# A change to a kernel

A Trainium2 kernel in raw Bass. Each change is traced through the code before it is run; then its result is given, and at the end why.

## The inputs

From the reference program:

~~~python
kernel_name = 'mk_gnn_resnorm_d4_gnn_r8_17ee26'
~~~

The reference program's inputs, by name, type and shape:

~~~text
x: float32 [6250, 64]
src: int32 [200000]
dst: int32 [200000]
edge_attr_32: float32 [200000, 32]
edge_attr_4: float32 [200000, 4]
edge_type_33: int32 [200000]
edge_type_64: int32 [200000]
L0_gnn_w1: float32 [32, 32]
L0_gnn_b1: float32 [32]
L0_gnn_w2: float32 [32, 1024]
L0_gnn_b2: float32 [1024]
L1_gnn_weight: float32 [8, 64, 64]
L1_gnn_w_comp: float32 [64, 8]
L1_gnn_loop_weight: float32 [64, 64]
L1_gnn_bias: float32 [64]
L2_gnn_weight: float32 [64, 64]
L2_gnn_bias: float32 [64]
L3_gnn_relation_emb: float32 [32, 64]
~~~

## The kernel

This version passes the check below. Parts that the changes do not touch are left out, as marked.

~~~python
from contextlib import ExitStack
import concourse.bass as bass
from concourse import mybir
ALU = mybir.AluOpType
ACT = mybir.ActivationFunctionType
F32 = mybir.dt.float32
I32 = mybir.dt.int32
U32 = mybir.dt.uint32
BF16 = mybir.dt.bfloat16
AX = mybir.AxisListType.X
P = 128
N, D, E = 6250, 64, 200000
# ... lines 13 to 15 left out
EP = 125
ET = E // EP
GS = 2 * P
BG = 8
BT = 2 * BG
NG = -(-(E + NC * (GS - 1)) // GS)
NB = -(-NG // BG)
NB += NB % 2
NG = NB * BG
NT = NG * 2
SLOTS = NG * GS
MUL, HID, SH, NBAS, NREL1 = 16, 32, 4, 8, 64
NREL3 = 32
HP = 3 * HID
RA = HP + 16
R_SH, R_SRC, R_LANE, R_COEF = HP, HP + 4, HP + 5, HP + 8
RB = 4
# ... lines 33 to 40 left out
CBITS = (NC - 1).bit_length()
PACK = 24 // CBITS
SEED = 2
class Chain:
    def __init__(self, eng, sem):
        self.eng, self.sem, self.n = eng, sem, 0
    def step(self, ins):
        self.n += 1
        ins.then_inc(self.sem, 1)
    def sync(self):
        self.eng.wait_ge(self.sem, self.n)
    def do(self, ins):
        self.step(ins)
        self.sync()
# ... lines 55 to 57 left out
def hold(eng, turn, sem, val):
    eng.wait_ge(sem, val)
    eng.sem_inc(turn, 1)
def alloc(nc, ctx):
    def sb(name, shape, dt=F32):
        return ctx.enter_context(nc.sbuf_tensor(name, shape, dt))
    def ps(name, shape, dt=F32):
        return ctx.enter_context(nc.psum_tensor(name, shape, dt))
    def sem(name):
        return ctx.enter_context(nc.semaphore(name))
    return sb, ps, sem
def rank_phase(nc, g, x, src, dst, rec_a, rec_b):
    with ExitStack() as ctx:
        sb, ps, sem = alloc(nc, ctx)
# ... lines 72 to 76 left out
        ones = g["ones_et"]
# ... lines 78 to 91 left out
        iota_done = sem("iota_done")
        fill_done = sem("fill_done")
        loaded = sem("loaded")
        x_zeroed = sem("x_zeroed")
        filled = sem("filled")
        chain_s = sem("rank_chain")
        counted = sem("counted")
        totals = sem("totals")
        grouped = sem("grouped")
        placed = sem("placed")
        compared = sem("compared")
        mapped = sem("mapped")
        block = ctx.enter_context(nc.Block())
        @block.gpsimd
        def _(pool):
            imprecise = dict(allow_small_or_imprecise_dtypes=True)
            pool.iota(g["row"][:, :], [[1, P]], base=0, channel_multiplier=0, **imprecise).then_inc(iota_done, 1)
            pool.iota(g["lane"][:, :], [[1, 1]], base=0, channel_multiplier=1, **imprecise).then_inc(iota_done, 1)
            pool.iota(gidx[:, :], [[1, NG]], base=0, channel_multiplier=0, **imprecise).then_inc(iota_done, 1)
            f = fill[:, :].rearrange("p (n r) -> p n r", r=RA)
            pool.memset(f[:, :, 0:R_LANE], 0.0).then_inc(fill_done, 1)
            pool.memset(f[:, :, R_LANE:R_LANE + 1], -1.0).then_inc(fill_done, 1)
            pool.memset(f[:, :, R_LANE + 1:RA], 0.0).then_inc(fill_done, 1)
# ... lines 115 to 118 left out
        def _(sp):
            for k, a in enumerate((dst, src)):
                sp.dma_start(raw[k][:, :], a).then_inc(loaded, 16)
            sp.wait_ge(x_zeroed, 1)
            full = (NC - 1) * P
            sp.dma_start(g["x"][:, 0:NC - 1, :], x[0:full, :].rearrange("(c p) d -> p c d", p=P)).then_inc(loaded, 16)
            sp.dma_start(g["x"][0:LAST, NC - 1, :], x[full:N, :]).then_inc(loaded, 16)
# ... lines 126 to 130 left out
            with sp.Fori(0, m_a) as m:
                sp.dma_start(ra[:, bass.ds(m, 1), :], fill[:, :]).then_inc(filled, 16)
            with sp.Fori(0, m_b) as m:
                sp.dma_start(rb[:, bass.ds(m, 1), :], fill_b[:, :]).then_inc(filled, 16)
            sp.wait_ge(filled, 16 * (m_a + m_b))
            sp.wait_ge(loaded, 64)
        @block.tensor
        def _(pe):
            pe.wait_ge(counted, 1)
            pe.matmul(p_small[0:NC, 0:1], count[:, :], g["ones"][0:EP, 0:1], start=True, stop=True).then_inc(totals, 1)
            pe.wait_ge(grouped, 1)
            pe.matmul(p_small[0:NC, 1:2], g["tri_in"][0:NC, 0:NC], gcol[:, 0:1], start=True, stop=True).then_inc(placed, 1)
            pe.matmul(p_offs[0:EP, 0:NC], g256[:, 0:EP], g["tri"][0:NC, 0:NC], start=True, stop=False)
            pe.matmul(p_offs[0:EP, 0:NC], g["tri"][0:EP, 0:EP], count[:, :], start=False, stop=True).then_inc(placed, 1)
            pe.wait_ge(compared, 1)
            for h in range(2):
                pe.matmul(p_map[:, h, 0:NG // 2], g["ones"][0:NC, 0:1], cmp[:, h * (NG // 2):(h + 1) * (NG // 2)],
                          start=True, stop=True).then_inc(mapped, 1)
        @block.vector
        def _(dve):
# ... lines 151 to 158 left out
            dve.wait_ge(loaded, 64)
# ... lines 160 to 172 left out
                    ch.do(dve.tensor_scalar(mask[:, :], high[:, :], g["row"][0:EP, bass.ds(c, 1)], 0.0, ALU.is_equal, ALU.add,
                                            accum_out=count[:, bass.ds(c, 1)]))
# ... lines 175 to 180 left out
                ch.do(dve.tensor_scalar(g256[:, :], g["ones"][0:NC, :], gcol[:, 0:1], float(GS), ALU.mult, ALU.mult))
# ... lines 182 to 197 left out
                ch.do(dve.scalar_tensor_tensor(out=g["map"][k][:, :], in0=four[:, :, 1], scalar=float(2 ** CBITS),
                                               in1=four[:, :, 0], op0=ALU.mult, op1=ALU.add))
                ch.restart()
                with dve.Fori(0, NC) as c:
                    ch.do(dve.tensor_scalar(mask[:, :], high[:, :], g["row"][0:EP, bass.ds(c, 1)], None, ALU.is_equal))
# ... lines 203 to 206 left out
def stage_phase(nc, g, type33, stage_b):
    with ExitStack() as ctx:
        sb, _, sem = alloc(nc, ctx)
# ... lines 210 to 212 left out
        staged = sb("staged_b", [EP, ET, RB])
        loaded, chain_s, packed, stored = (sem("st_" + n) for n in ("loaded", "chain", "packed", "stored"))
        block = ctx.enter_context(nc.Block())
        @block.sync
        def _(sp):
            sp.dma_start(t33[:, :], type33).then_inc(loaded, 16)
            sp.wait_ge(packed, 1)
            sp.dma_start(stage_b[:, :, :], staged[:, :, :]).then_inc(stored, 16)
            sp.wait_ge(stored, 16)
        @block.vector
        def _(dve):
# ... lines 224 to 227 left out
            dve.wait_ge(loaded, 16)
            ch.do(dve.tensor_scalar(rel[:, :], t33[:, :], -1.0, None, ALU.add))
            ch.do(dve.tensor_scalar(neg[:, :], rel[:, :], 0.0, float(NREL3), ALU.is_lt, ALU.mult))
            ch.do(dve.tensor_tensor(staged[:, :, 2], rel[:, :], neg[:, :], ALU.add))
            dve.sem_inc(packed, 1)
def scatter_phase(nc, g, ea_t, ea4, type64, w1, b1, w_comp, rec_a):
    with ExitStack() as ctx:
        sb, ps, sem = alloc(nc, ctx)
        C = 16
        NBLK = ET // C
        W = C * EP
        K_ONE = NREL1 + HID
        K_ALL = K_ONE + 1
        M_ALL = HID + NBAS
        w_all = sb("w_all", [K_ALL, M_ALL])
        zeros = sb("zeros", [P, P], BF16)
        scrap = sb("scrap", [1, 2, HID])
        kinds = [sb(f"kinds{q}", [K_ALL, W]) for q in range(2)]
        t64 = [sb(f"t64_{q}", [NREL1, W], I32) for q in range(2)]
        rec = [sb(f"rec{q}", [EP, C, RA]) for q in range(2)]
        hid = [sb(f"hid{q}", [EP, C, HID]) for q in range(2)]
        rest = sb("hid_rest", [EP, C, HID])
# ... lines 250 to 255 left out
        mask, run, order = sb("s_mask", [EP, ET]), sb("s_run", [EP, ET]), sb("s_order", [EP, ET])
        count, offs = sb("s_count", [EP, NC + 1]), sb("s_offs", [EP, NC + 1])
        gi, gcol = sb("s_gi", [NC, 2], I32), sb("s_gcol", [NC, 2])
        g256, cmp, maps = sb("s_g256", [NC, P]), sb("s_cmp", [NC, NG]), sb("s_maps", [1, NG])
        p_mix = ps("s_mix", [P, 512])
        MAP0 = 64
        counted, totals, grouped, placed, compared, mapped, kept_map = (
            sem("s_" + n) for n in ("counted", "totals", "grouped", "placed", "compared", "mapped", "kept_map"))
        loaded = sem("s_loaded")
        w_zeroed = sem("s_w_zeroed")
        in_loaded = [sem(f"in_loaded{q}") for q in range(2)]
        sh_loaded = [sem(f"sh_loaded{q}") for q in range(2)]
        sent = [sem(f"sent{q}") for q in range(2)]
        ready = sem("s_ready")
        chain_s = sem("s_chain")
        typed = sem("typed")
        hots = sem("hots")
# ... lines 273 to 276 left out
        turn = sem("s_turn")
        block = ctx.enter_context(nc.Block())
        @block.sync
        def _(sp):
            sp.wait_ge(w_zeroed, 1)
            sp.dma_start(w_all[0:NREL1, HID:M_ALL], w_comp).then_inc(loaded, 16)
            sp.dma_start(w_all[NREL1:K_ONE, 0:HID], w1).then_inc(loaded, 16)
            sp.dma_start(w_all[K_ONE:K_ALL, 0:HID], b1).then_inc(loaded, 16)
            with sp.Fori(0, NBLK // 2) as it:
                for q in range(2):
# ... lines 287 to 291 left out
                    sp.dma_start(rec[q][:, :, R_SH:R_SH + SH], ea4[:, bass.ds(b * C, C), :]).then_inc(sh_loaded[q], 16)
        @block.gpsimd
        def _(pool):
            for q in range(2):
                pool.dma_start(scrap[:, q, :], b1).then_inc(sent[q], 16)
            with pool.Fori(0, NBLK // 2) as it:
                for q in range(2):
# ... lines 299 to 302 left out
                    for j in range(C):
                        pool.indirect_dma_start(rec_a[:, :], bass.IndirectOffsetOnAxis(ap=slot[q][:, j:j + 1], axis=0),
                                                rec[q][:, j, :], None).then_inc(sent[q], 16)
# ... lines 306 to 308 left out
        def _(pe):
            pe.wait_ge(ready, 1)
            pe.wait_ge(loaded, 48)
            for k in range(2):
                pe.matmul(p_deg[k][:, 0:NC], zeros[:, :], zeros[:, 0:NC], start=True, stop=False, skip_group_check=True)
            pe.sem_inc(edges_done, SEED)
            pe.sem_inc(deg_done, 1)
            def blocks(it):
                for q in range(2):
# ... lines 318 to 321 left out
                    for j in range(C):
                        ins = pe.matmul(p_all[q][0:EP, j // 8, (j % 8) * M_ALL:(j % 8 + 1) * M_ALL], kinds[q][:, j * EP:(j + 1) * EP],
                                        w_all[:, :], start=True, stop=True)
                    ins.then_inc(edges_done, 1)
                    hold(pe, turn, hots, b + 1)
                    for k in range(2):
                        for j in range(C):
                            ins = pe.matmul(p_deg[k][:, 0:NC], ohl[:, k, j, :], ohh[:, k, j, :], start=False,
                                            stop=False, skip_group_check=True)
                    ins.then_inc(deg_done, 1)
# ... lines 332 to 365 left out
        def _(dve):
# ... lines 367 to 370 left out
            ch.step(dve.tensor_copy(p_row[:, 0:P], g["row"][:, :]))
# ... lines 372 to 377 left out
            lane3 = p_row[0:EP, 0:P].unsqueeze(1).broadcast_to([EP, C, P])
# ... lines 379 to 381 left out
                ch.do(dve.tensor_scalar(mask[:, :], high[:, :], g["row"][0:EP, bass.ds(c, 1)], 0.0, ALU.is_equal, ALU.add,
                                        accum_out=count[:, bass.ds(c, 1)]))
            def order_node(c):
                ch.do(dve.tensor_scalar(mask[:, :], high[:, :], g["row"][0:EP, bass.ds(c, 1)], None, ALU.is_equal))
# ... lines 386 to 395 left out
                ch.do(dve.tensor_scalar(g256[:, :], g["ones"][0:NC, :], gcol[:, 0:1], float(GS), ALU.mult, ALU.mult))
# ... lines 397 to 412 left out
                ch.do(dve.scalar_tensor_tensor(out=g["map"][1][:, :], in0=four[:, :, 1], scalar=float(2 ** CBITS),
                                               in1=four[:, :, 0], op0=ALU.mult, op1=ALU.add))
# ... lines 415 to 456 left out
def shared(g, names):
    for n in names:
        if n not in g["sems"]:
            g["sems"][n] = g["top"].enter_context(g["nc"].semaphore(n))
    return [g["sems"][n] for n in names]
def clear_shared(nc, sems):
# ... lines 463 to 467 left out
def bc(ap, shape):
    return ap.broadcast_to(shape)
# ... lines 470 to 474 left out
def norm_phase(nc, g, upd, scale, table, tag, bias=None, relu=False):
    with ExitStack() as ctx:
        sb, ps, sem = alloc(nc, ctx)
# ... lines 478 to 480 left out
        both = shared(g, ("n_chain", "var_done", "root_done", "x_done"))
# ... lines 482 to 516 left out
def times_phase(nc, g, src, weight, width, dst, tag, w=None):
    with ExitStack() as ctx:
        sb, ps, sem = alloc(nc, ctx)
        K = 7
        stage = sb("stage" + tag, [P, K, D])
        turned = sb("turned" + tag, [D, 8, P])
        w = sb("w" + tag, [D, width]) if w is None else w
        p_turn = ps("p_turn" + tag, [D, 8, P])
        p_out = ps("p_out" + tag, [P, 512])
        loaded = sem("t_loaded" + tag)
        both = shared(g, ("staged", "turn_done", "copied", "out_done", "kept", "t_turn"))
        staged, turn_done, copied, out_done, kept, turn = both
# ... lines 529 to 531 left out
        def _(sp):
            if weight is not None:
                sp.dma_start(w[:, :], weight).then_inc(loaded, 16)
            else:
                sp.sem_inc(loaded, 16)
            sp.wait_ge(loaded, 16)
        @block.vector
        def _(dve):
            dve.sem_inc(kept, 1)
            with dve.Fori(0, NC // K) as i:
                hold(dve, turn, kept, i + 1)
                dve.tensor_copy(stage[:, :, :], src[:, bass.ds(i * K, K), 0:D]).then_inc(staged, 1)
                hold(dve, turn, out_done, i + 1)
                dve.tensor_copy(dst[:, bass.ds(i * K, K), 0:width],
                                p_out[:, 0:K * width].rearrange("p (k d) -> p k d", d=width)).then_inc(kept, 1)
        @block.tensor
        def _(pe):
            pe.wait_ge(loaded, 16)
            with pe.Fori(0, NC // K) as i:
                hold(pe, turn, staged, i + 1)
                for k in range(K):
                    ins = pe.transpose(p_turn[:, k, :], stage[:, k, :], g["ident"][:, :])
                ins.then_inc(turn_done, 1)
                hold(pe, turn, copied, i + 1)
                for k in range(K):
                    ins = pe.matmul(p_out[:, k * width:(k + 1) * width], turned[:, k, :], w[:, :], start=True, stop=True)
                ins.then_inc(out_done, 1)
        @block.scalar
        def _(act):
            with act.Fori(0, NC // K) as i:
                hold(act, turn, turn_done, i + 1)
                act.activation(turned[:, 0:K, :], p_turn[:, 0:K, :], ACT.Copy).then_inc(copied, 1)
# ... lines 564 to 569 left out
def chunks(eng, gmap, word):
    v = eng.value_load(gmap[0:1, bass.ds(word, 1)], min_val=0, max_val=2 ** (CBITS * PACK) - 1)
    regs = [eng.to_reg((v >> (CBITS * f)) & (2 ** CBITS - 1)) for f in range(PACK)]
    return [eng.bass.s_assert_within(eng.snap(r), 0, NC - 1,
                                     skip_runtime_bounds_check_because="the map's entries are made with a minimum with NC - 1")
            for r in regs]
def add_groups(dve, ch, chunk, acc, part):
    for k, c in enumerate(chunk):
        at = acc[:, bass.ds(c, 1), :]
        ch.do(dve.tensor_tensor(at, at, part(k), ALU.add))
def product_phase(nc, g, x, w2, b2, rec_a, stage_b, rec_b, acc):
    with ExitStack() as ctx:
        sb, ps, sem = alloc(nc, ctx)
        COLS = 4 * MUL * MUL
        KH = HID + 1
        SB = ET // BT
        w2s, w_rest = sb("w2s", [KH, COLS]), sb("w_rest", [KH, COLS])
        w_part = [sb(f"w_part{k}", [KH, COLS], BF16) for k in range(3)]
        w_stack = [sb(f"w_stack{k}", [3 * KH, COLS], BF16) for k in range(2)]
        K3 = 3 * HID
        ident_b = sb("l0_ident_b", [P, P], BF16)
        rec = [sb(f"l0_rec{q}", [P, BT, RA]) for q in range(2)]
        idx = [sb(f"l0_idx{q}", [P, BT], U32) for q in range(2)]
        rcb = [sb(f"l0_rcb{q}", [EP, BT, RB]) for q in range(2)]
        hot = [sb(f"l0_hot{q}", [P, BT, P]) for q in range(2)]
        xg = [sb(f"l0_xg{q}", [P, BT, D]) for q in range(2)]
        feat = [sb(f"feat{q}", [P, BT, 6, MUL]) for q in range(2)]
        vec = sb("vec", [P, BT, 3 * MUL])
# ... lines 598 to 604 stand in the diff
        loaded, rec_in = sem("l0_loaded"), [sem(f"rec_in{q}") for q in range(2)]
        gathered = [sem(f"l0_gathered{q}") for q in range(2)]
        rcb_in, rcb_sent = [sem(f"rcb_in{q}") for q in range(2)], [sem(f"rcb_sent{q}") for q in range(2)]
# ... lines 608 to 613 stand in the diff
        def _(sp):
            sp.dma_start(w2s[0:HID, :], w2).then_inc(loaded, 16)
            sp.dma_start(w2s[HID:HID + 1, :], b2).then_inc(loaded, 16)
            sp.wait_ge(w_split, 1)
            for k, parts in enumerate(((0, 1, 2), (0, 1, 0))):
                for i, part in enumerate(parts):
                    sp.dma_start(w_stack[k][i * HID:(i + 1) * HID, :], w_part[part][0:HID, :]).then_inc(w_stacked, 16)
                    sp.dma_start(w_stack[k][K3 + i:K3 + i + 1, :], w_part[part][HID:KH, :]).then_inc(w_stacked, 16)
# ... lines 622 to 627 stand in the diff
                sp.dma_start(rcb[q][:, :, :], stage_b[:, q * BT:(q + 1) * BT, :]).then_inc(rcb_in[q], 16)
            with sp.Fori(0, SB // 2 - 1) as it:
                for q in range(2):
# ... lines 631 to 633 left out
            with sp.Fori(SB // 2 - 1, NB // 2) as it:
# ... lines 635 to 637 left out
        def _(pool):
            ch = Chain(pool, pc)
            def one(it, q, scattering):
                b = it * 2 + q
                hold(pool, turn, rec_in[q], it * 16 + 16)
                ch.step(pool.tensor_copy(idx[q][:, :], rec[q][:, :, R_SRC]))
                ch.step(pool.tensor_copy(g["src_a"][:, bass.ds(b * BT, BT)], rec[q][:, :, R_SRC]))
                ch.step(pool.tensor_copy(g["lane_a"][:, bass.ds(b * BT, BT)], rec[q][:, :, R_LANE]))
# ... lines 646 to 650 left out
                f, r = feat[q], rec[q]
                x0 = xg[q][:, :, 0:MUL]
                x1 = xg[q][:, :, MUL:D].rearrange("p t (u i) -> p t u i", i=3)
# ... lines 654 to 666 stand in the diff
                    hold(pool, turn, rcb_in[q], it * 16 + 16)
                    for j in range(BT):
                        pool.indirect_dma_start(rec_b[:, :], bass.IndirectOffsetOnAxis(ap=rcb[q][:, j, 3:4].bitcast(U32), axis=0),
                                                rcb[q][:, j, :], None).then_inc(rcb_sent[q], 16)
            with pool.Fori(0, SB // 2) as it:
                for q in range(2):
                    one(it, q, True)
            with pool.Fori(SB // 2, NB // 2) as it:
                for q in range(2):
                    one(it, q, False)
            for q in range(2):
                pool.wait_ge(rcb_sent[q], 16 * BT * (SB // 2))
# ... lines 679 to 694 stand in the diff
                hold(pe, turn, kept, b * Q + (k + SEED))
                for j in range(4):
                    part = rec[q][:, 4 * k + j, 0:HP].bitcast(BF16)
                    pe.transpose(p_turn[:, j, 0, :],
                                 part[:, 0:3 * HID], ident_b[:, :])
                    ins = pe.transpose(p_turn[:, j, 1, :], part[:, 3 * HID:6 * HID], ident_b[:, :])
                ins.then_inc(turned, 1)
            def tile(b, j):
                hold(pe, turn, tile_done, b * BT + (3 if j == 0 else j if j < 3 else j + 1))
                for i in range(2):
                    for h in range(2):
                        ins = pe.matmul(p_rad[j % 3][:, h * 512:(h + 1) * 512], hid_t[j // 4 % 2][0:K3 + 3 * (1 - i), j % 4, i, :],
                                        w_stack[i][0:K3 + 3 * (1 - i), h * 512:(h + 1) * 512], start=(i == 0), stop=(i == 1))
                ins.then_inc(rad_done, 1)
            def first_tiles(b, q, trip):
                hold(pe, turn, rec_in[q], trip * 16 + 16)
                turn_quad(b, q, 0)
                hold(pe, turn, kept, b * Q + (1 + SEED))
# ... lines 713 to 716 left out
            def body(b, q, it, left):
                for j in range(3, BT):
                    if j % 4 == 0:
                        hold(pe, turn, kept, b * Q + (j // 4 + 1 + SEED))
                    tile(b, j)
                    if j % 4 == 0 and j + 4 < BT:
                        turn_quad(b, q, j // 4 + 1)
# ... lines 724 to 732 stand in the diff
        @block.vector
        def _(dve):
            ch = Chain(dve, chain_s)
            alpha = (2.0 * MUL) ** -0.5
            ch.step(dve.tensor_copy(ident_b[:, :], g["ident"][:, :]))
            for q in range(2):
# ... lines 739 to 746 stand in the diff
            ch.do(dve.tensor_copy(w_part[1][:, :], w_rest[:, :]))
            ch.do(dve.tensor_tensor(w_part[2][:, :], w_rest[:, :], w_part[1][:, :], ALU.subtract))
# ... lines 749 to 760 stand in the diff
                f, o = feat[q], prod[j % 3]
                ch.step(dve.tensor_tensor(o[:, 0:48, :].rearrange("p (a w) u -> p a w u", a=3), w[:, 0:3],
                                          bc(f[:, j, 0:3, :].unsqueeze(2), [P, 3, MUL, MUL]), ALU.mult))
                ch.step(dve.tensor_tensor(o[:, 48:96, :].rearrange("p (w i) u -> p w i u", i=3),
                                          bc(w[:, 3].unsqueeze(2), [P, MUL, 3, MUL]),
                                          bc(f[:, j, 3:6, :].unsqueeze(1), [P, MUL, 3, MUL]), ALU.mult))
            def reduce(j, behind):
                dve.wait_ge(chain_s, ch.n - behind)
                ch.step(dve.tensor_reduce(red[:, j, :], prod[j % 3][:, :, :], AX, ALU.add))
            EARLY = BG + 2
            def first_tiles(b, q, add=lambda k: None):
                dve.wait_ge(feat_done, b + 1)
                products(b, q, 0)
                products(b, q, 1)
                dve.wait_ge(chain_s, ch.n - 2)
                dve.sem_inc(tile_done, 1)
                reduce(0, 2)
                dve.wait_ge(chain_s, ch.n - 1)
                dve.sem_inc(tile_done, 1)
                for j in range(2, EARLY):
                    products(b, q, j)
                    reduce(j - 1, 2)
                    dve.wait_ge(chain_s, ch.n - 1)
# ... lines 784 to 810 stand in the diff
                    first_tiles(b + 1, 1 - q, add)
                else:
                    for k in range(BG):
                        add(k)
                        ch.sync()
# ... lines 816 to 822 stand in the diff
            all_blocks(dve, NB, body)
            ch.do(dve.tensor_scalar(g["inv_out"][:, :], g["deg"][1][:, :], 1.0, None, ALU.max))
            ch.do(dve.reciprocal(g["inv_out"][:, :], g["inv_out"][:, :]))
def quad_blocks(eng, blocks, body):
    with eng.Fori(0, blocks // 4 - 1) as it:
# ... lines 828 to 831 left out
def relation_phase(nc, g, table, rec_a, z):
    with ExitStack() as ctx:
        sb, ps, sem = alloc(nc, ctx)
        idx = [sb(f"l1_idx{u}", [P, BT], U32) for u in range(4)]
        coef = [sb(f"coef{u}", [P, BT, NBAS]) for u in range(4)]
        hot = [sb(f"l1_hot{q}", [P, BT, P]) for q in range(2)]
        xg = [sb(f"l1_xg{u}", [P, BT, D]) for u in range(4)]
        outer = [sb(f"outer{k}", [P, 2, NBAS, D]) for k in range(3)]
        p_sum = [ps(f"l1_sum{k}", [P, NBAS * D]) for k in range(4)]
# ... lines 841 to 844 left out
        both = shared(g, ["h_" + n for n in ("row_ready", "coef_ready", "coef_used", "idx_ready", "hot_done", "outer_done", "sum_done",
                                             "turn", "chain", "added")])
        row_ready, coef_ready, coef_used, idx_ready, hot_done, outer_done, sum_done, turn, chain_s, added = both
        ctx.callback(clear_shared, nc, both)
# ... lines 849 to 851 left out
        def _(sp):
            sp.sem_inc(coef_ready, 4)
            with sp.Fori(0, NB // 4) as it:
                for u in range(4):
                    b = it * 4 + u
                    sp.wait_ge(coef_ready, b + 1)
                    for k in range(2):
                        sp.dma_start(coef[u][:, :, :].rearrange("p (n k) r -> p n k r", k=2)[:, :, k, :],
                                     ra[:, bass.ds(b * BG, BG), k, R_COEF:RA]).then_inc(coef_in[u], 16)
        @block.scalar
        def _(act):
            act.activation(p_row[:, 0:P], g["row"][:, :], ACT.Copy).then_inc(row_ready, 1)
            with act.Fori(0, NB // 4) as it:
                for u in range(4):
# ... lines 866 to 868 left out
                    act.activation(p_coef[u % 2][:, 0:BT * NBAS].rearrange("p (t n) -> p t n", n=NBAS), coef[u][:, :, :], ACT.Copy).then_inc(coef_ready, 1)
# ... lines 870 to 880 left out
        def _(pe):
            pe.sem_inc(sum_done, SEED)
            with pe.Fori(0, NB // 2) as it:
                for q in range(2):
                    b = it * 2 + q
                    hold(pe, turn, hot_done, b + 1)
                    for k in range(BG):
                        hold(pe, turn, outer_done, b * BG + (k + 1))
                        hold(pe, turn, added, b * BG + (k + 1))
                        for j in range(2):
                            ins = pe.matmul(p_sum[k % 4][:, :], hot[q][:, 2 * k + j, :],
                                            outer[k % 3][:, j, :, :].rearrange("p b d -> p (b d)"), start=(j == 0), stop=(j == 1))
                        ins.then_inc(sum_done, 1)
        @block.vector
        def _(dve):
# ... lines 896 to 900 left out
            dve.sem_inc(coef_used, SEED)
            dve.sem_inc(added, 4)
            dve.wait_ge(row_ready, 1)
            lane3 = bc(p_row[:, 0:P].unsqueeze(1), [P, BT, P])
            def hots(q, b):
                ch.do(dve.tensor_tensor(hot[q][:, :, :], lane3, bc(g["lane_a"][:, bass.ds(b * BT, BT)].unsqueeze(2), [P, BT, P]),
                                        ALU.is_equal))
                dve.sem_inc(hot_done, 1)
            def body(b, u, it, left):
                chunk = []
                def add(k):
                    dve.wait_ge(sum_done, b * BG + (k + 1 + SEED))
# ... lines 913 to 917 left out
                for k in range(BG):
# ... lines 919 to 921 left out
                    if k % PACK == 0:
                        chunk.extend(chunks(dve, g["map"][0], b * (BG // PACK) + k // PACK))
# ... lines 924 to 934 left out
                if left == 2:
                    dve.tensor_copy(idx[u][:, :], g["src_a"][:, bass.ds((b + 4) * BT, BT)]).then_inc(idx_ready, 1)
                if left:
                    hots((u + 1) % 2, b + 1)
                for k in (BG - 2, BG - 1):
# ... lines 940 to 944 left out
            hots(0, 0)
            ch.restart()
            quad_blocks(dve, NB, body)
def basis_phase(nc, g, z, wt, acc):
    with ExitStack() as ctx:
        sb, ps, sem = alloc(nc, ctx)
        K = NBAS * D // P
        w = sb("basis_w", [P, K, D])
        stage = sb("b_stage", [P, K, P])
        turned = sb("b_turned", [P, K, P])
        p_turn = ps("b_turn", [P, K, P])
        p_out = ps("b_out", [P, D])
        loaded, staged, turn_done, copied, out_done, kept, turn = (sem("b_" + n) for n in (
            "loaded", "staged", "turn_done", "copied", "out_done", "kept", "turn"))
        block = ctx.enter_context(nc.Block())
        @block.sync
        def _(sp):
            sp.dma_start(w[:, :, :], wt.rearrange("(k p) d -> p k d", p=P)).then_inc(loaded, 16)
            sp.wait_ge(loaded, 16)
        @block.vector
        def _(dve):
            dve.sem_inc(kept, 1)
            with dve.Fori(0, NC) as i:
                hold(dve, turn, kept, i + 1)
                dve.tensor_copy(stage[:, :, :].rearrange("p k d -> p (k d)").unsqueeze(1), z[:, bass.ds(i, 1), :]).then_inc(staged, 1)
                hold(dve, turn, out_done, i + 1)
                at = acc[:, bass.ds(i, 1), :]
                dve.tensor_tensor(at, at, p_out[:, :].unsqueeze(1), ALU.add).then_inc(kept, 1)
        @block.tensor
        def _(pe):
            pe.wait_ge(loaded, 16)
            with pe.Fori(0, NC) as i:
                hold(pe, turn, staged, i + 1)
                for k in range(K):
                    ins = pe.transpose(p_turn[:, k, :], stage[:, k, :], g["ident"][:, :])
                ins.then_inc(turn_done, 1)
                hold(pe, turn, copied, i + 1)
                for k in range(K):
                    ins = pe.matmul(p_out[:, :], turned[:, k, :], w[:, k, :], start=(k == 0), stop=(k == K - 1))
                ins.then_inc(out_done, 1)
        @block.scalar
        def _(act):
            with act.Fori(0, NC) as i:
                hold(act, turn, turn_done, i + 1)
                act.activation(turned[:, :, :], p_turn[:, :, :], ACT.Copy).then_inc(copied, 1)
def bias_phase(nc, g, bias, row, tag):
    with ExitStack() as ctx:
        _, _, sem = alloc(nc, ctx)
# ... lines 993 to 995 left out
        def _(sp):
            sp.dma_start(row[:, :], bias.broadcast_to([P, D])).then_inc(done, 16)
            sp.wait_ge(done, 16)
def spread_phase(nc, g, table, acc):
    with ExitStack() as ctx:
        sb, ps, sem = alloc(nc, ctx)
        idx = [sb(f"l2_idx{u}", [P, BT], U32) for u in range(4)]
        hot = [sb(f"l2_hot{q}", [P, BT, P]) for q in range(2)]
        xg = [sb(f"l2_xg{u}", [P, BT, D]) for u in range(4)]
        p_sum = [ps(f"l2_sum{q}", [P, BG, D]) for q in range(2)]
        p_row = ps("l2_row", [P, 512])
        gathered = [sem(f"l2_gathered{u}") for u in range(4)]
        both = shared(g, ["h_" + n for n in ("row_ready", "idx_ready", "hot_done", "sum_done", "added", "turn", "chain")])
        row_ready, idx_ready, hot_done, sum_done, added, turn, chain_s = both
# ... lines 1010 to 1012 left out
        def _(act):
            act.activation(p_row[:, 0:P], g["row"][:, :], ACT.Copy).then_inc(row_ready, 1)
            for u in range(4):
                act.activation(idx[u][:, :], g["src_a"][:, u * BT:(u + 1) * BT], ACT.Copy).then_inc(idx_ready, 1)
            with act.Fori(0, NB // 4 - 1) as it:
                for u in range(4):
                    b = it * 4 + u
                    hold(act, turn, sum_done, b + 1)
                    act.activation(idx[u][:, :], g["src_a"][:, bass.ds((b + 4) * BT, BT)], ACT.Copy).then_inc(idx_ready, 1)
# ... lines 1022 to 1031 left out
        def _(pe):
            with pe.Fori(0, NB // 4) as it:
                for u in range(4):
# ... lines 1035 to 1038 left out
                    for j in range(BT):
                        ins = pe.matmul(p_sum[u % 2][:, j // 2, :], hot[u % 2][:, j, :], xg[u][:, j, :], start=(j % 2 == 0),
# ... lines 1041 to 1043 left out
        def _(dve):
# ... lines 1045 to 1049 left out
            lane3 = bc(p_row[:, 0:P].unsqueeze(1), [P, BT, P])
            def hots(q, b):
                ch.do(dve.tensor_tensor(hot[q][:, :, :], lane3,
                                        bc(g["lane_a"][:, bass.ds(b * BT, BT)].unsqueeze(2), [P, BT, P]), ALU.is_equal))
                dve.sem_inc(hot_done, 1)
            def body(b, u, it, left):
                if left:
                    hots((u + 1) % 2, b + 1)
                chunk = [c for w in range(BG // PACK) for c in chunks(dve, g["map"][0], b * (BG // PACK) + w)]
# ... lines 1059 to 1065 left out
def scale_phase(nc, g, h, table):
    with ExitStack() as ctx:
        _, _, sem = alloc(nc, ctx)
        stored = sem("sc_stored")
        both = shared(g, ("n_chain", "var_done", "root_done", "x_done"))
# ... lines 1071 to 1093 left out
        _, _, sem = alloc(nc, ctx)
# ... lines 1095 to 1103 left out
        _, _, sem = alloc(nc, ctx)
# ... lines 1105 to 1110 left out
def load_src_order(nc, g, rec_b, rel_emb, rel_tab, rel_t):
    with ExitStack() as ctx:
        sb, ps, sem = alloc(nc, ctx)
        rec = sb("b_rec", [P, NG, 2, RB])
        sq = sb("rel_sq", [NREL3, D])
        p_rel = ps("p_rel", [D, NREL3])
        rec_in, rel_in = sem("ld_rec_in"), sem("ld_rel_in")
        both = shared(g, ("n_chain", "var_done", "root_done", "x_done"))
        chain_s, squared, rooted, turned = both
# ... lines 1120 to 1151 left out
def point_phase(nc, g, tab, parts, table, tag):
    with ExitStack() as ctx:
        sb, ps, sem = alloc(nc, ctx)
# ... lines 1155 to 1158 left out
        both = shared(g, ("pt_chain", "pt_squared", "pt_rooted", "pt_warped", "pt_done"))
# ... lines 1160 to 1203 left out
def rows_phase(nc, g, rel_tab, rel_parts, lane_rel, rows_l, rows_r, list_i, list_e):
    with ExitStack() as ctx:
        sb, ps, sem = alloc(nc, ctx)
# ... lines 1207 to 1213 left out
        both = shared(g, ("n_chain", "var_done", "root_done", "x_done"))
        turned, chain_s, staged, split = both
# ... lines 1216 to 1218 left out
        def _(pe):
            for k, name in enumerate(("lane_b", "rel_b")):
                for c in range(n):
                    ins = pe.transpose(p_rows[k][:, c, :], g[name][:, c * P:(c + 1) * P], g["ident_b"][:, :])
# ... lines 1223 to 1254 left out
def hop_phase(nc, g, parts, rel_parts, lane_rel, rows_l, rows_r, list_i, list_e, table, acc, tag):
    with ExitStack() as ctx:
        sb, ps, sem = alloc(nc, ctx)
# ... lines 1258 to 1263 left out
        hot = [sb(f"h_hot{k}" + tag, [P, HP8, P]) for k in range(3)]
# ... lines 1265 to 1275 left out
        p_sum = [ps(f"h_sum{k}" + tag, [P, BG, D]) for k in range(2)]
        p_row = ps("h_row" + tag, [P, 512])
        gathered = [sem(f"h_gathered{q}" + tag) for q in range(2)]
        both = shared(g, ["h_" + n for n in ("hot_done", "edge_hot", "picked", "taken", "rel_taken", "sum_done", "tails_used", "tails_read", "ends_used",
                                             "turn", "row_ready", "chain", "asked", "told", "relu_done", "added", "scaled",
                                             "rows_in0", "rows_in1", "rows_in2", "idx_in0", "idx_in1", "ends_in0", "ends_in1")])
# ... lines 1282 to 1417 left out
        def _(dve):
# ... lines 1419 to 1439 left out
            def hots(q, b, m):
                z = slice(m * HP8, m * HP8 + HP8)
                if m >= 3:
                    dve.wait_ge(sum_done, b * (2 * HU) + (m - 2))
                ch.do(tt(hot[m % 3][:, :, :], lane3, bc(ends[q][:, 0, z].unsqueeze(2), [P, HP8, P]), ALU.is_equal))
                dve.sem_inc(edge_hot, 1)
# ... lines 1446 to 1470 left out
            def body(b, q, it, left):
# ... lines 1472 to 1602 left out
                chunk = []
# ... lines 1604 to 1642 left out
def unit_phase(nc, g, acc, ent, ent_from, ent_to, tab, tag):
    with ExitStack() as ctx:
        sb, ps, sem = alloc(nc, ctx)
        sq = sb("u_sq" + tag, [P, NC, D])
        t = sb("u_t" + tag, [P, 3, NC])
        kept = sem("u_kept" + tag)
        both = shared(g, ("u_chain", "u_squared", "u_rooted", "u_done"))
# ... lines 1650 to 1681 left out
        _, _, sem = alloc(nc, ctx)
# ... lines 1683 to 1690 left out
        _, _, sem = alloc(nc, ctx)
# ... lines 1692 to 1698 left out
def run(nc, x, src, dst, ea_t, ea4, type33, type64, w1, b1, w2, b2, wt, w_comp, loop_w, bias1, w_l2, bias2, rel_emb, out):
# ... lines 1700 to 1709 left out
    with ExitStack() as top:
        sb, _, _ = alloc(nc, top)
# ... lines 1712 to 1714 left out
        with ExitStack() as early:
# ... lines 1716 to 1736 left out
            bias = sbe("bias", [P, D])
# ... lines 1738 to 1794 left out
def kernel(**inputs):
# ... lines 1796 to 1800 left out
    laid = [
        ("x", a["x"]), ("src", a["src"].reshape(EP, ET)), ("dst", a["dst"].reshape(EP, ET)),
        ("ea_t", a["edge_attr_32"].reshape(EP, ET, HID).transpose(2, 1, 0).reshape(HID, E)),
# ... lines 1804 to 1811 stand in the diff
    ]
    nc = _bacc.Bacc("TRN2", target_bir_lowering=False, num_devices=1, dynamic_dma_scratch_size=8192)
    arrays, args = {}, []
# ... lines 1815 to 1823 left out
~~~

## The check

Each version is built for the chip and then run in the instruction-level simulator with its race detector on. The run must end, and the outputs must be finite and agree with the reference within bounds. A version can fail by a data race, a semaphore race, a deadlock, NaN or inf, wrong values, a read of memory that it has not written, or a refusal by the build. The simulator fills memory that was never written with NaN and refuses most reads of bytes that still belong to an earlier tile.

## Change 1, to the kernel above

~~~diff
--- before.py
+++ after.py
@@ -598,7 +598,7 @@
         hid_t = [sb(f"hid_t{q}", [3 * KH, 4, 2, P], BF16) for q in range(2)]
         prod = [sb(f"prod{k}", [P, 96, MUL]) for k in range(3)]
         red = sb("red", [P, BT, 96])
-        msg = sb("msg", [P, BT, D])
+        msg = sb("msg", [P, BT, 3 * MUL])
         p_turn = ps("l0_turn", [K3, 4, 2, P], BF16)
         p_rad = [ps(f"p_rad{q}", [P, COLS]) for q in range(3)]
         p_sum = ps("l0_sum", [P, BG, D])
@@ -608,6 +608,7 @@
         turned, kept, rad_done, tile_done, msg_done, sum_done, rec_used, w_done, turn, chain_s, pc, feat_done, w_split, w_stacked, added = (
             sem("l0_" + n) for n in ("turned", "kept", "rad_done", "tile_done", "msg_done", "sum_done",
                                      "rec_used", "w_done", "turn", "chain", "pool_chain", "feat_done", "w_split", "w_stacked", "added"))
+        away, hot_done = sem("l0_away"), sem("l0_hot_done")
         block = ctx.enter_context(nc.Block())
         ra = rec_a.rearrange("(n p k) r -> p n (k r)", p=P, k=2)
         @block.sync
@@ -622,6 +623,7 @@
             def load(it, q):
                 b = it * 2 + q
                 sp.wait_ge(rec_used, b + 1)
+                sp.wait_ge(hot_done, b + 1)
                 sp.dma_start(rec[q][:, :, :].rearrange("p (n k) r -> p n (k r)", k=2),
                              ra[:, bass.ds(b * BG, BG), :]).then_inc(rec_in[q], 16)
             for q in range(2):
@@ -654,13 +656,13 @@
                 sh0, sh1 = r[:, :, R_SH:R_SH + 1], r[:, :, R_SH + 1:R_SH + SH]
                 v4 = vec[:, :, :].rearrange("p t (u i) -> p t u i", i=3)
                 ch.step(pool.tensor_tensor(v4, x1, bc(sh1.unsqueeze(2), [P, BT, MUL, 3]), ALU.mult))
-                ch.step(pool.tensor_tensor(f[:, :, 0, :], x0, bc(sh0, [P, BT, MUL]), ALU.mult))
-                ch.step(pool.tensor_copy(f[:, :, 2, :], x0))
+                ch.step(pool.tensor_tensor(f[:, :, 2, :], x0, bc(sh0, [P, BT, MUL]), ALU.mult))
+                ch.step(pool.tensor_copy(f[:, :, 1, :], x0))
                 for i in range(3):
                     ch.step(pool.tensor_tensor(f[:, :, 3 + i, :], x1[:, :, :, i], bc(sh0, [P, BT, MUL]), ALU.mult))
                 ch.sync()
-                ch.do(pool.tensor_tensor(f[:, :, 1, :], v4[:, :, :, 0], v4[:, :, :, 1], ALU.add))
-                ch.do(pool.tensor_tensor(f[:, :, 1, :], f[:, :, 1, :], v4[:, :, :, 2], ALU.add))
+                ch.do(pool.tensor_tensor(f[:, :, 0, :], v4[:, :, :, 0], v4[:, :, :, 1], ALU.add))
+                ch.do(pool.tensor_tensor(f[:, :, 0, :], f[:, :, 0, :], v4[:, :, :, 2], ALU.add))
                 pool.sem_inc(feat_done, 1)
                 ch.restart()
                 if scattering:
@@ -679,16 +681,30 @@
         @block.scalar
         def _(act):
             act.sem_inc(kept, SEED)
-            with act.Fori(0, NB) as b:
-                for k in range(BT // 4):
-                    hold(act, turn, turned, b * (BT // 4) + k + 1)
-                    hold(act, turn, rad_done, b * BT + 4 * k + 1)
-                    act.activation(hid_t[k % 2][0:K3, :, :, :], p_turn[:, :, :, :], ACT.Copy).then_inc(kept, 1)
+            act.sem_inc(hot_done, SEED)
+            def hots(b, q, it):
+                hold(act, turn, rec_in[q], it * 16 + 16)
+                hold(act, turn, sum_done, b + 1)
+                for j in range(BT):
+                    ins = act.activation(hot[q][:, j, :], g["row"][:, :], ACT.Abs, scale=-1.0, bias=rec[q][:, j, R_LANE:R_LANE + 1])
+                ins.then_inc(away, 1)
+                hold(act, turn, away, b + 1)
+                act.activation(hot[q][:, :, :], hot[q][:, :, :], ACT.Relu, scale=-1.0, bias=g["ones"][:, 0:1]).then_inc(hot_done, 1)
+            with act.Fori(0, NB // 2) as it:
+                for q in range(2):
+                    b = it * 2 + q
+                    for k in range(BT // 4):
+                        hold(act, turn, turned, b * (BT // 4) + k + 1)
+                        hold(act, turn, rad_done, b * BT + 4 * k + 1)
+                        act.activation(hid_t[k % 2][0:K3, :, :, :], p_turn[:, :, :, :], ACT.Copy).then_inc(kept, 1)
+                        if k == 1:
+                            hots(b, q, it)
         @block.tensor
         def _(pe):
             pe.wait_ge(w_done, 1)
             pe.wait_ge(w_stacked, 12 * 16)
             pe.sem_inc(added, 1)
+            pe.sem_inc(sum_done, SEED)
             pe.sem_inc(rad_done, 5)
             Q = BT // 4
             def turn_quad(b, q, k):
@@ -724,9 +740,11 @@
                 if left:
                     first_tiles(b + 1, 1 - q, it + q)
                 hold(pe, turn, msg_done, b + 1)
+                hold(pe, turn, hot_done, b + 1 + SEED)
                 hold(pe, turn, added, b + 1)
                 for j in range(BT):
-                    ins = pe.matmul(p_sum[:, j // 2, :], hot[q][:, j, :], msg[:, j, :], start=(j % 2 == 0), stop=(j % 2 == 1))
+                    pe.matmul(p_sum[:, j // 2, :], hot[q][:, j, :], red[:, j, 2 * MUL:6 * MUL], start=(j % 2 == 0), stop=False)
+                    ins = pe.matmul(p_sum[:, j // 2, MUL:D], hot[q][:, j, :], msg[:, j, :], start=False, stop=(j % 2 == 1))
                 ins.then_inc(sum_done, 1)
             first_tiles(0, 0, 0)
             all_blocks(pe, NB, body)
@@ -739,8 +757,9 @@
                 ch.step(dve.memset(hid_t[q][K3:K3 + 3, :, :, :], 1.0))
             ch.step(dve.memset(acc[:, :, :], 0.0))
             dve.wait_ge(loaded, 32)
-            ch.step(dve.tensor_scalar(w2s[:, 0:MUL * MUL], w2s[:, 0:MUL * MUL], alpha, None, ALU.mult))
-            ch.step(dve.tensor_scalar(w2s[:, MUL * MUL:COLS], w2s[:, MUL * MUL:COLS], alpha * 3.0 ** -0.5, None, ALU.mult))
+            for a in range(4):
+                path = slice(a * MUL * MUL, (a + 1) * MUL * MUL)
+                ch.step(dve.tensor_scalar(w2s[:, path], w2s[:, path], alpha if a == 2 else alpha * 3.0 ** -0.5, None, ALU.mult))
             ch.sync()
             ch.do(dve.tensor_copy(w_part[0][:, :], w2s[:, :]))
             ch.do(dve.tensor_tensor(w_rest[:, :], w2s[:, :], w_part[0][:, :], ALU.subtract))
@@ -749,12 +768,8 @@
             dve.sem_inc(w_split, 1)
             ch.restart()
             dve.sem_inc(w_done, 1)
-            lane3 = bc(g["row"][:, :].unsqueeze(1), [P, BT, P])
             dve.sem_inc(tile_done, 3)
             dve.sem_inc(rec_used, SEED)
-            def hots(q, trip):
-                dve.wait_ge(rec_in[q], trip * 16 + 16)
-                ch.step(dve.tensor_tensor(hot[q][:, :, :], lane3, bc(rec[q][:, :, R_LANE:R_LANE + 1], [P, BT, P]), ALU.is_equal))
             def products(b, q, j):
                 dve.wait_ge(rad_done, b * BT + (j + 1 + 5))
                 w = p_rad[j % 3][:, :].rearrange("p (a w u) -> p a w u", a=4, u=MUL)
@@ -784,27 +799,26 @@
                     dve.sem_inc(tile_done, 1)
                     add(j - 2)
             def body(b, q, it, left):
+                chunk = []
                 for j in range(EARLY, BT):
                     products(b, q, j)
                     reduce(j - 1, 2)
                     dve.wait_ge(chain_s, ch.n - 1)
                     dve.sem_inc(tile_done, 1)
+                    if j >= BT - BG // PACK:
+                        chunk.extend(chunks(dve, g["map"][0], b * (BG // PACK) + (j - (BT - BG // PACK))))
                 reduce(BT - 1, 0)
-                chunk = [c for w in range(BG // PACK) for c in chunks(dve, g["map"][0], b * (BG // PACK) + w)]
                 ch.sync()
                 sh1 = rec[q][:, :, R_SH + 1:R_SH + SH]
-                m1 = msg[:, :, MUL:D].rearrange("p t (w i) -> p t w i", i=3)
-                ch.step(dve.tensor_tensor(msg[:, :, 0:MUL], red[:, :, 0:MUL], red[:, :, MUL:2 * MUL], ALU.add))
-                ch.do(dve.tensor_tensor(m1, bc(red[:, :, 32:48].unsqueeze(3), [P, BT, MUL, 3]),
-                                        bc(sh1.unsqueeze(2), [P, BT, MUL, 3]), ALU.mult))
+                m1 = msg[:, :, :].rearrange("p t (w i) -> p t w i", i=3)
+                ch.step(dve.tensor_tensor(m1, bc(red[:, :, MUL:2 * MUL].unsqueeze(3), [P, BT, MUL, 3]),
+                                          bc(sh1.unsqueeze(2), [P, BT, MUL, 3]), ALU.mult))
+                ch.do(dve.tensor_tensor(red[:, :, 2 * MUL:3 * MUL], red[:, :, 2 * MUL:3 * MUL], red[:, :, 0:MUL], ALU.add))
                 dve.sem_inc(rec_used, 1)
-                ch.do(dve.tensor_tensor(msg[:, :, MUL:D], msg[:, :, MUL:D], red[:, :, 48:96], ALU.add))
                 dve.sem_inc(msg_done, 1)
-                if left:
-                    hots(1 - q, it + q)
                 def add(k):
                     if k == 0:
-                        dve.wait_ge(sum_done, b + 1)
+                        dve.wait_ge(sum_done, b + 1 + SEED)
                     at = acc[:, bass.ds(chunk[k], 1), :]
                     ch.step(dve.tensor_tensor(at, at, p_sum[:, k:k + 1, :], ALU.add))
                 if left:
@@ -816,7 +830,6 @@
                 ch.sync()
                 dve.sem_inc(added, 1)
                 ch.restart()
-            hots(0, 0)
             first_tiles(0, 0)
             ch.sync()
             ch.restart()
@@ -1804,8 +1817,8 @@
         ("ea4", a["edge_attr_4"].reshape(EP, ET, SH)), ("type33", a["edge_type_33"].reshape(EP, ET)),
         ("type64", a["edge_type_64"].reshape(EP, ET).T.reshape(1, E)),
         ("w1", a["L0_gnn_w1"]), ("b1", a["L0_gnn_b1"].reshape(1, HID)),
-        ("w2", a["L0_gnn_w2"].reshape(HID, 4, MUL, MUL)[:, [0, 3, 1, 2]].transpose(0, 1, 3, 2).reshape(HID, 4 * MUL * MUL)),
-        ("b2", a["L0_gnn_b2"].reshape(4, MUL, MUL)[[0, 3, 1, 2]].transpose(0, 2, 1).reshape(1, 4 * MUL * MUL)),
+        ("w2", a["L0_gnn_w2"].reshape(HID, 4, MUL, MUL)[:, [3, 1, 0, 2]].transpose(0, 1, 3, 2).reshape(HID, 4 * MUL * MUL)),
+        ("b2", a["L0_gnn_b2"].reshape(4, MUL, MUL)[[3, 1, 0, 2]].transpose(0, 2, 1).reshape(1, 4 * MUL * MUL)),
         ("wt", a["L1_gnn_weight"].reshape(NBAS * D, D)), ("w_comp", a["L1_gnn_w_comp"]), ("loop_w", a["L1_gnn_loop_weight"]),
         ("bias1", a["L1_gnn_bias"].reshape(1, D)), ("w_l2", a["L2_gnn_weight"]), ("bias2", a["L2_gnn_bias"].reshape(1, D)),
         ("rel_emb", a["L3_gnn_relation_emb"]),
~~~

### Trace

1. Hunks, in order.
 - `msg` shrinks from `[P, BT, D]` to `[P, BT, 3 * MUL]`, which is 64 to 48 floats per tile.
 - Two semaphores are added, `away` and `hot_done`.
 - The `sp` function `load` gains a wait on `hot_done`.
 - Pool's `feat` slots are permuted: dot product to slot 0, plain x0 to 1, x0·sh0 to 2.
 - ACT builds `hot[q]` with Abs and Relu, using `away`, `hot_done`, `sum_done`.
 - PE seeds `sum_done` by 2, waits on `hot_done`, and issues two scatter matmuls per tile, one reading `red`, one reading `msg`, into `p_sum`.
 - DVE scales `w2s` by path, loses its `hots`, reads `chunk` inside the tile loop, forms `msg` from 48 columns, updates `red` in place, and shifts its `sum_done` wait.
 - The host order of `w2` and `b2` becomes `[3, 1, 0, 2]`.

2. Path permutation. Formerly slots 0..3 held original paths 0, 3, 1, 2 with features x0·sh0, dot, x0, x1·sh0. Now slots 0..3 hold 3, 1, 0, 2 with dot, x0, x0·sh0, x1·sh0. Each path keeps its feature. The scale is `alpha if a == 2`, and slot 2 is original path 0, which had plain alpha before. `red` columns are therefore 0:16 dot, 16:32 x0, 32:48 x0·sh0, 48:96 vector. The arithmetic agrees.

3. Scatter operands. `red[:, j, 2 * MUL:6 * MUL]` is 64 columns and fills `p_sum[:, j // 2, :]`. `msg[:, j, :]` is 48 columns into 16:64. The scalar part is 32:48 plus 0:16, added in place first. The vector part is 48:96 plus `m1`. `p_sum` is 8·64·4 = 2048 bytes, one bank. At j=0 `start=True` clears the bank's bits and the 64 columns are overwritten and marked; the `msg` matmul adds on 16:64; j=1 adds on both. At j=2 the bits are cleared again, but group 0 is finished and the Trainium skill's PSUM page says the clear leaves data alone. Could columns 0:16, whose last matmul has `stop=False`, matter? On the chip that page gives `last_mm` no effect. How the group check views it is not shown, so nothing is rested on it.

4. One-hot on ACT. `scale=-1.0` with the lane as bias gives |lane − row|; Relu of 1 minus that is 1 on a match and 0 for other integers, and lane −1 gives 1 − (1 + row) ≤ 0, so 0. The second activation reads what sixteen wrote: the last carries `away`, and `hold(act, turn, away, b + 1)` waits for it; the PSUM page calls the ScalarE queue strict FIFO. Values at b=0, 1, 2 are 1, 2, 3, one per block. It closes.

5. `hot_done` and `sum_done` counts. `hot_done` starts at 2. The load of block b waits for b+1: blocks 0 and 1 need 1 and 2, already met; block 2 needs 3, reached when block 0's hot is built, so `rec[0]` is not replaced under ACT. PE waits `b + 1 + SEED`, 3 for block 0. `sum_done` starts at 2: ACT before hot of block 2 waits for 3, block 0's scatter. DVE's `add(0)` waits for b+3, its own block's scatter. All agree with the buffer count of two for `hot` and `rec`.

6. Could ACT deadlock? In block b it copies quads 0 and 1, then waits for block b−2's scatter. PE issues that scatter after `first_tiles(b - 1, ...)`, whose quad 0 ACT has copied earlier. At b=2 ACT needs scatter 0, which precedes PE's `body` of block 1, and quads 2 and 3 of block 1 precede block 2 on ACT. No cycle.

7. `chunk` in the loop: BT=16, BG=8, PACK = 24//6 = 4 (NC = 49 for 6250 nodes by 128 lanes, so CBITS = 6), thus `j >= 14` reads words 2b and 2b+1. Same eight entries as before.

8. `rec_used` now follows `m1` and the in-place add, the latter with `ch.do`, whose wait covers both steps. `sh1` has been read by then. This closes.

9. Moved read: PE now reads `red`, a single buffer `sb("red", [P, BT, 96])`. Formerly only DVE touched it, and PE read `msg`. Who writes `red` next, and after what? `reduce` is
 `dve.wait_ge(chain_s, ch.n - behind)` and then `tensor_reduce(red[:, j, :], ...)`. It waits only on DVE's own chain.

10. Take b=0 with a following block. DVE does `dve.sem_inc(msg_done, 1)`, then reaches `first_tiles(1, 1, add)`. That waits `feat_done` ≥ 2 (Pool), runs `products(1, 1, 0)` and `products(1, 1, 1)`, then `reduce(0, 2)`, which writes `red[:, 0, :]`. Next comes j=2: `products(1, 1, 2)`, `reduce(1, 2)`, which writes `red[:, 1, :]`, and only after that `add(0)`, which holds the first `dve.wait_ge(sum_done, b + 1 + SEED)`.

11. Does `rad_done` order these writes behind the scatter? `products` waits for `b * BT + (j + 1 + 5)`: 22, 23, 24 for block 1's tiles 0, 1, 2. PE's body of block 0 runs `first_tiles(b + 1, 1 - q, it + q)` before `hold(pe, turn, msg_done, b + 1)`. The inner lines of PE's `first_tiles` are partly left out, but `body` starts at `range(3, BT)`, so tiles 0 to 2 belong to it. Their increments come before the scatter and say nothing of it. Only tile 3, issued in the next `body`, would follow the scatter, and `products(1, 1, 3)` comes after both writes.

12. Other possible orders: `tile_done` runs DVE to PE; `added` is waited by PE and was raised by DVE earlier (seed 1 for block 0); `hot_done` comes from ACT to PE; `feat_done` from Pool. None carries the scatter's completion back to DVE before `reduce(0)`. So PE's matmul on `red[:, 0, 32:96]` and DVE's write of `red[:, 0, 0:96]` have no path between them, likewise for tile 1. The same holds at a middle block. The last block, with `left` false, is free of it.

13. `red[:, 2, :]` is written by `reduce(2, 2)` after `add(0)` has waited, so tiles 2 to 15 are ordered. `msg` is next written in the following body, after every `add`, so it is ordered too. The fault is confined to tiles 0 and 1. If the write lands first, the scatter would also use the next block's sums.

14. Forecast: the formulas, counts and one-hot hold, and no build fault is established. The missing order between PE's new reads of `red` and the next block's first two reductions exists on every schedule from block 0 on, so the race detector should report a data race before outputs are compared.

Verdict before the run: it fails with a data race (chance of passing: 5 in 100).

### Result

The version failed with a data race.

~~~text
RaceCondition: Single-core race (core 0)
WRITE(red) without proper synchronization with prior op READ(red) which is PE instruction #4939, but this WRITE is only synchronized with PE instructions through #4934.
Prior Instruction I-2077 :  PE Matmult out=[dt.float32@l0_sum_set:[[512, 128], [1, 64]]] in=[dt.float32@red_set+32:[[1536, 128], [1, 64]], dt.float32@l0_hot0_set:[[2048, 128], [1, 128]]] start_tensor_calc=True stop_tensor_calc=False tile_size=(128, 128) tile_position=(0, 0) 
Current Instruction I-2938 : DVE TensorReduce wait:S[l0_chain]>=23 out=[dt.float32@red_set:[[1536, 128], [1, 96]]] in=[dt.float32@prod0_set:[[1536, 128], [16, 96], [1, 16]]] op=AluOpType.add axis=AxisListType.X  update:S[l0_chain]++1
~~~

## Trying a fix

Steps 10 to 12 found this: I-2077, PE #4939, reads `red[:, 0, 32:96]` for the scatter; I-2938 is `reduce(0, 2)`, writing `red[:, 0, :]` after `l0_chain` alone, with PE known only through #4934. One `sum_done` wait before that reduction also covers tile 1.

~~~diff
--- before.py
+++ after.py
@@ -790,4 +790,5 @@
                 dve.wait_ge(chain_s, ch.n - 2)
                 dve.sem_inc(tile_done, 1)
+                dve.wait_ge(sum_done, b + SEED)
                 reduce(0, 2)
                 dve.wait_ge(chain_s, ch.n - 1)
~~~

`b + SEED` means scatter `b - 1`: 2 for block 0, met by the seed, and 3 for block 1. PE's printed holds before that scatter need DVE only up to `msg_done` and earlier increments, so no cycle shows. Every later write of `red` follows this wait. The remaining risk is a hidden fault, chiefly the accumulation group whose columns 0:16 never get `stop=True`, or values from the ACT one-hot. Chance of passing: 84 in 100.

The patched version stopped with an error in the simulator.

~~~text
RuntimeError: Attempt to update semaphore #111 load_done1 but uncleared and last updated by mapped
~~~

### A second try, on top of the first

The run shows the first fault gone: no race on `red` is reported, and another fault that it hid now shows. The message says that semaphore #111, now `load_done1`, was last updated by `mapped` and not cleared. `mapped` is one of the rank phase's own semaphores; `load_done1` stands in no printed line, so likely a later phase's. A freed number has been handed out again, likely because fresh ones ran out. Change 1 set it off with `away, hot_done = sem("l0_away"), sem("l0_hot_done")`, two more in the phase. A repair can give two back. `w_done` repeats `w_split`, raised just before by DVE after `ch.sync()`. `w_stacked` can be `loaded`: its twelve increments come after `w_split`, hence after DVE's wait for 32, and the total is (2 + 12) * 16 = 224.

~~~diff
--- before.py
+++ after.py
@@ -606,7 +606,7 @@
         gathered = [sem(f"l0_gathered{q}") for q in range(2)]
         rcb_in, rcb_sent = [sem(f"rcb_in{q}") for q in range(2)], [sem(f"rcb_sent{q}") for q in range(2)]
-        turned, kept, rad_done, tile_done, msg_done, sum_done, rec_used, w_done, turn, chain_s, pc, feat_done, w_split, w_stacked, added = (
+        turned, kept, rad_done, tile_done, msg_done, sum_done, rec_used, turn, chain_s, pc, feat_done, w_split, added = (
             sem("l0_" + n) for n in ("turned", "kept", "rad_done", "tile_done", "msg_done", "sum_done",
-                                     "rec_used", "w_done", "turn", "chain", "pool_chain", "feat_done", "w_split", "w_stacked", "added"))
+                                     "rec_used", "turn", "chain", "pool_chain", "feat_done", "w_split", "added"))
         away, hot_done = sem("l0_away"), sem("l0_hot_done")
         block = ctx.enter_context(nc.Block())
@@ -619,6 +619,6 @@
             for k, parts in enumerate(((0, 1, 2), (0, 1, 0))):
                 for i, part in enumerate(parts):
-                    sp.dma_start(w_stack[k][i * HID:(i + 1) * HID, :], w_part[part][0:HID, :]).then_inc(w_stacked, 16)
-                    sp.dma_start(w_stack[k][K3 + i:K3 + i + 1, :], w_part[part][HID:KH, :]).then_inc(w_stacked, 16)
+                    sp.dma_start(w_stack[k][i * HID:(i + 1) * HID, :], w_part[part][0:HID, :]).then_inc(loaded, 16)
+                    sp.dma_start(w_stack[k][K3 + i:K3 + i + 1, :], w_part[part][HID:KH, :]).then_inc(loaded, 16)
             def load(it, q):
                 b = it * 2 + q
@@ -702,6 +702,6 @@
         @block.tensor
         def _(pe):
-            pe.wait_ge(w_done, 1)
-            pe.wait_ge(w_stacked, 12 * 16)
+            pe.wait_ge(w_split, 1)
+            pe.wait_ge(loaded, 14 * 16)
             pe.sem_inc(added, 1)
             pe.sem_inc(sum_done, SEED)
@@ -768,5 +768,4 @@
             dve.sem_inc(w_split, 1)
             ch.restart()
-            dve.sem_inc(w_done, 1)
             dve.sem_inc(tile_done, 3)
             dve.sem_inc(rec_used, SEED)
~~~

The phase again makes as many semaphores as before change 1, so later phases should get numbers as in the passing version. PE keeps DVE's edge through `w_split` and the stacked weights through `loaded` at 224. Risks are a use of the dropped names on a left-out line, an allocation rule that differs from the inferred one, and wrong values, since the outputs have not yet been compared. Chance of passing: 85 in 100.

The patched version passed the check.

The last run confirms that the patched version builds, ends and agrees with the reference; it was not run on a chip. The added `sum_done` wait cures the race, giving up any overlap of the first two reductions with the previous scatter. Merging the semaphores drops no needed order. The second patch does not clear semaphore #111; it only brings the number of semaphores made in this phase back to what it was. That fresh semaphore numbers had run out remains a guess about left-out lines. Neither merge was tested alone, and no other printed place needs mending.

## Why change 1 failed

The deciding rule is on the Trainium skill's architecture page: engines run in parallel and synchronize only through semaphores. DVE's own chain says nothing of PE's reads. In the kernel before change 1, PE's scatter read `msg`, which DVE rewrote only in the next `body`, after `add(0)` had waited for the scatter. Without that order a chip could scatter the next block's sums; this was not run.

The second fault follows another rule, which the simulator's refusal shows: a semaphore that an earlier phase updated and left uncleared may not be updated under a new name. What protected the later phases before was likely the smaller number of semaphores made before them.

The trace in hindsight. Steps 9 to 12 decided the first fault. The `rad_done` waits of 22, 23 and 24 for block 1 and the `sum_done` value b+3 hold when recounted. Step 11 leans on partly omitted PE lines in `first_tiles`, though `range(3, BT)` supports its reading; step 7 takes NC as 49, whose definition is left out.

The message settles tile 0; tile 1, claimed in step 12, is likely by the same code. Step 3 left open how the group check treats the accumulation flags; the patched version keeps them and passes.

Step 1 lists the two added semaphores, but no step asks whether later phases can still be given clean ones. The first try's run raised that question, since the race had stopped the earlier run.

To carry over. When a consumer on another engine is moved from a staging tile to the producer's own single buffer, find the producer's next write to that buffer and check that it is ordered after the consumer's completion, directly or through other waits, especially where the next block's first tiles start early. When a change adds semaphores, check also what the later phases will be given.
